# A change to a kernel

A Trainium2 kernel in raw Bass. Each change is traced through the code before it is run; then its result is given, and at the end why.

## The inputs

From the reference program:

~~~python
kernel_name = 'mk_xattn_ffn_d1_seqx_r8_74f95d'
~~~

The reference program's inputs, by name, type and shape:

~~~text
x: float32 [4, 256, 256]
itok_BxS_13_99985: int32 [4, 256]
ctx_2048: float32 [4, 256, 256]
L0_ffn_router_w: float32 [16, 256]
L0_ffn_e_bias: float32 [16]
L0_ffn_gate_up_proj: float32 [16, 192, 256]
L0_ffn_down_proj: float32 [16, 256, 96]
L0_ffn_shared_gate_w: float32 [96, 256]
L0_ffn_shared_up_w: float32 [96, 256]
L0_ffn_shared_down_w: float32 [256, 96]
~~~

## The kernel

This version passes the check below. Parts that the changes do not touch are left out, as marked.

~~~python
from contextlib import ExitStack
import concourse.bass as bass
from concourse import mybir
F32 = mybir.dt.float32
F32R = mybir.dt.float32r
I32 = mybir.dt.int32
U8 = mybir.dt.uint8
BF16 = mybir.dt.bfloat16
ALU = mybir.AluOpType
ACT = mybir.ActivationFunctionType
AX = mybir.AxisListType
P = 128
TOKENS = 1024
D = 256
KC = D // P
HALF = 512
HALVES = TOKENS // HALF
TT = HALF // P
E1 = 4
VOCAB = 12500
PER_EXPERT = VOCAB // E1
EPS = 1e-5
E2 = 16
TOP = 4
I = 96
CH = E2 * I // P
ITEMS = CH + 1
RW = I
SHK = P + I
# ... lines 30 to 36 stand in the diff
STAGE = 1024
SLOTS = 4
# ... lines 39 to 52 stand in the diff
        def sem(name):
            return ctx.enter_context(nc.semaphore(name))
        x = sb("x", [P, HALVES * TT, D])
        xt = sb("xt", [P, KC, TOKENS])
        stage = sb("stage", [P, SLOTS, STAGE])
        ctx_hi = sb("ctx_hi", [P, E1, KC, D], F32R)
        ctx_lo = sb("ctx_lo", [P, E1, KC, D], F32R)
        gu_hi = sb("gu_hi", [P, GU], F32R)
        gu_lo = sb("gu_lo", [P, GU], F32R)
        wd_hi = sb("wd_hi", [P, ITEMS, D], F32R)
        wd_lo = sb("wd_lo", [P, ITEMS, D], F32R)
        consts_sb = sb("consts_sb", [P, P + E2 + GROUPS])
        pick_rows = sb("pick_rows", [P, GROUPS, GROUP], F32R)
        warm = sb("warm", [P, HALF], BF16)
# ... lines 67 to 75 stand in the diff
        xn_lo = sb("xn_lo", [P, HALVES, KC, HALF], F32R)
        act_sb = sb("act_sb", [P, 2, HALF])
        prod = sb("prod", [P, 2, HALF])
        hid = sb("hid", [P, 2, HALF])
# ... lines 80 to 82 left out
        bias = sb("bias", [P, E2])
# ... lines 84 to 89 left out
        wsume = sb("wsume", [P, TT])
        winv = sb("winv", [P, TT])
        comb = sb("comb", [P, TT, E2])
        comb_parts = sb("comb_parts", [P, TT, 2 * E2], F32R)
# ... lines 94 to 100 stand in the diff
        ids_in, xt_in, bias_in, consts_in = sem("ids_in"), sem("xt_in"), sem("bias_in"), sem("consts_in")
        out_written = sem("out_written")
        w_hi, w_lo = sem("w_hi"), sem("w_lo")
# ... lines 104 to 110 stand in the diff
        h1_high = sem("h1_high")
        z_picked = sem("z_picked")
        x1_done = sem("x1_done")
        rw_done, logits_done, scored, combined, combt_done = sem("rw_done"), sem("logits_done"), sem("scored"), sem("combined"), sem("combt_done")
        gate_done, up_done, silu_done, prod_done = sem("gate_done"), sem("up_done"), sem("silu_done"), sem("prod_done")
        hid_done, hhi_done, hlo_done, down_done = sem("hid_done"), sem("hhi_done"), sem("hlo_done"), sem("down_done")
        acc_done, out_ready = sem("acc_done"), sem("out_ready")
        early = 8
        items = [(0, c) for c in range(early + 1)] + [(1, 0)]
        items += [(0, c) for c in range(early + 1, ITEMS)] + [(1, c) for c in range(1, ITEMS)]
# ... lines 121 to 130 stand in the diff
            if g == place[1, 0] - 2:
                side_order += [("n2", 1, 0, 4), ("n2", 1, 1, 5)]
            if g == place[1, 0] + 1:
                side_order += [("router", 1, 0, 5)]
            if g == place[1, 1] - 1:
                side_order += [("combt", 1, 0, 5)]
        side_at = {u[:3]: n for n, u in enumerate(side_order)}
        def wait_side_read(eng, b, n):
            before = [u for u in side_order[:n] if u[3] == b]
            if not before:
                return
            what, h, k, _ = before[-1]
            if what in ("n1", "n2"):
# ... lines 144 to 151 stand in the diff
                eng.wait_ge(prod_done, routed(place[h, k]))
            elif what == "router":
# ... lines 154 to 159 stand in the diff
            return I if c == 0 else P
        def gu_cols(c, k, up):
            if c == 0:
                at = k * SHK + up * P
                return slice(at, at + I)
            at = SH + (c - 1) * CW + (k * 2 + up) * P
            return slice(at, at + P)
        def outs(h):
            last = h == HALVES - 1
# ... lines 169 to 178 stand in the diff
            eng.wait_ge(h1_done if layer == 1 else x1_done, h * KC + m + 1)
        downs = [place[h, c] for h in range(HALVES) for c in range(ITEMS)]
        downs_at = {g: [g] for g in range(N)}
        downs_at[place[1, 0]] = []
# ... lines 183 to 186 left out
        def routed(g):
            return sum(c > 0 for _, c in items[:g + 1])
        def wait_down(eng, g):
            h, c = items[g]
            if c == ITEMS - 1:
                eng.wait_ge(acc_done, (h + 1) * KC)
# ... lines 193 to 201 stand in the diff
            if what == "ctx":
                e = at // (KC * D)
                st = st.rearrange("p (k f) -> p k f", k=KC)
                return ctx_d[:, e], st, ctx_hi[:, e], ctx_lo[:, e]
            if what == "gu":
                return gu_d[:, at:at + cols], st, gu_hi[:, at:at + cols], gu_lo[:, at:at + cols]
            if what == "wd0":
                st = stage[0:I, n % SLOTS, 0:cols]
                return wd0_d, st, wd_hi[0:I, 0], wd_lo[0:I, 0]
# ... lines 211 to 216 stand in the diff
            def load_piece(n):
                if n >= SLOTS:
                    sp.wait_ge(w_hi, n - SLOTS + 1)
                    sp.wait_ge(w_lo, n - SLOTS + 1)
                dram, st, _, _ = piece_aps(n)
                sp.dma_start(st, dram).then_inc(slot_in[n % SLOTS], 16)
            sp.dma_start(x[:, 0:TT // 2], x_d[:, 0:TT // 2]).then_inc(x_in[0], 16)
            sp.dma_start(x[:, TT // 2:TT], x_d[:, TT // 2:TT]).then_inc(x_in[1], 16)
            load_piece(0)
            sp.dma_start(consts_sb[:], consts_d).then_inc(consts_in, 16)
            for n in range(1, SLOTS):
# ... lines 228 to 238 stand in the diff
                    s = slice(h * HALF + t.start, h * HALF + t.stop)
                    sp.dma_start(out_d[:, k, s], xt[:, k, s]).then_inc(out_written, 16)
            for h in range(HALVES):
                write_output(h)
            sp.wait_ge(out_written, 16 * sum(len(outs(h)) for h in range(HALVES)))
        @block.gpsimd
        def _(pool):
            nc.gpsimd.memset(warm[:], 0.0).then_inc(warm_set, 1)
            nc.gpsimd.memset(power[:], -0.5).then_inc(consts, 1)
            nc.gpsimd.memset(biased[:, :, E2:], SENTINEL).then_inc(consts, 1)
            pool.wait_ge(consts, 2)
            def low_part(n):
# ... lines 251 to 275 stand in the diff
                act.wait_ge(slot_in[n % SLOTS], 16 * (n // SLOTS + 1))
                _, st, hi, _ = piece_aps(n)
                nc.scalar.activation(hi, st, ACT.Copy).then_inc(w_hi, 1)
            def x_high(what, h, k):
                act.wait_ge(side_done, side_at[what, h, k] + 1)
                if what == "n2":
                    act.wait_ge(z_done, (mixed[1, h, KC - 1] + 1) * E1)
                nc.scalar.activation(xn_hi[:, h, k], side_bank(what, h, k)[:], ACT.Copy).then_inc(xhi_done, 1)
            def first_z(n):
# ... lines 285 to 308 stand in the diff
                    nc.scalar.activation(x[:, at:at + TT // KC].rearrange("p t d -> p (t d)"),
                                         side_bank("x1", h, pair)[:], ACT.Copy).then_inc(x1_copied, 1)
            def router_logits(h):
                act.wait_ge(gate_done, place[h, 0] + 1)
                if h:
                    act.wait_ge(side_done, side_at["router", h - 1, 0] + 1)
                nc.scalar.activation(logits[RW:, :], gate_bank(place[h, 0])[RW:, :], ACT.Copy).then_inc(logits_done, 1)
            def silu_gate(g):
# ... lines 317 to 320 left out
                else:
                    act.wait_ge(h1_done, HALVES * KC)
                nc.scalar.activation(act_sb[0:w, g % 2], gate_bank(g)[0:w, :], ACT.Silu).then_inc(silu_done, 1)
            def hid_high(g):
                w = widths(items[g][1])
                act.wait_ge(hid_done, g + 1)
                if g in former:
                    wait_down(act, former[g])
                elif g < RING:
# ... lines 330 to 374 stand in the diff
                    x_high("n2", 1, 1)
                if g == place[1, 0] + 2:
                    score(1)
                if g == place[1, 0]:
                    router_logits(1)
                silu_gate(g)
                if g == 1:
# ... lines 382 to 390 stand in the diff
            def step(ins):
# ... lines 392 to 423 stand in the diff
                dve.wait_ge(side_done, side_at[what, h, k] + 1)
                nc.vector.tensor_tensor(xn_lo[:, h, k], side_bank(what, h, k)[:], xn_hi[:, h, k].bitcast(F32),
                                        ALU.subtract).then_inc(xlo_done, 1)
            def thresholds(h, experts=range(1, E1)):
                dve.wait_ge(ids_in, 16)
                for e in experts:
                    last = step(nc.vector.tensor_scalar(beyond[:, e - 1, h * HALF:(h + 1) * HALF],
                                                        ids[:, h * HALF:(h + 1) * HALF],
                                                        float(e * PER_EXPERT), None, ALU.is_ge))
                return last
            def pick(n, masked, experts=range(1, E1)):
                h = mixes[n][1]
                dve.wait_ge(z_first, n + 1)
                dve.wait_ge(dstep, masked)
                for e in experts:
                    dve.wait_ge(z_done, n * E1 + e + 1)
# ... lines 440 to 446 stand in the diff
                dve.wait_ge(z_silu, b + 1)
                last = step(nc.vector.tensor_tensor(hid[:, b % 2], act_sb[:, n % 2], prod[:, n % 2], ALU.mult))
                dve.wait_ge(dstep, last)
                nc.vector.tensor_scalar(h_hi[:, b], hid[:, b % 2], 1.0, None, ALU.mult).then_inc(h1_high, 1)
                dve.wait_ge(h1_high, b + 1)
                nc.vector.tensor_tensor(h_lo[:, b], hid[:, b % 2], h_hi[:, b].bitcast(F32),
                                        ALU.subtract).then_inc(h1_done, 1)
            def add_block_1(n):
                _, h, m = mixes[n]
                dve.wait_ge(xt_in, 16)
                dve.wait_ge(z_picked, (n + 1) * (E1 - 1))
                o = xt[:, m, h * HALF:(h + 1) * HALF]
                nc.vector.tensor_tensor(o, prod[:, n % 2], o, ALU.add).then_inc(x1_done, 1)
            def router_low_rows():
                n = gu_piece(0)
                dve.wait_ge(w_hi, n + 1)
                dve.wait_ge(w_lo, n + 1)
                hi, lo = (w[:, 0:SH].rearrange("p (k c) -> p k c", k=KC) for w in (gu_hi, gu_lo))
                nc.vector.tensor_copy(hi[:, :, RW + E2:RW + 2 * E2], lo[:, :, RW:RW + E2].bitcast(F32)).then_inc(rw_done, 1)
            def mark_best(h):
                dve.wait_ge(scored, h + 1)
                dve.wait_ge(consts, 2)
                dve.wait_ge(bias_in, 16)
                last = step(nc.vector.tensor_tensor(
                    biased[:, :, 0:E2], scores[:], bias[:].unsqueeze(1).to_broadcast([P, TT, E2]), ALU.add))
                dve.wait_ge(dstep, last)
                for t in range(TT):
                    last = step(nc.vector.max(best[:, t], biased[:, t, 0:E2]))
                dve.wait_ge(dstep, last)
                last = step(nc.vector.memset(best[:, :, TOP:], SENTINEL))
                dve.wait_ge(dstep, last)
                for t in range(TT):
                    last = step(nc.vector.match_replace(marked[:, t], best[:, t], biased[:, t], MARK))
                return last
            def normalise_scores(h, marks):
# ... lines 482 to 484 left out
                last = step(nc.vector.scalar_tensor_tensor(out=weight[:], in0=marked[:, :, 0:E2], scalar=MARK, in1=scores[:],
# ... lines 486 to 489 left out
                last = step(nc.vector.tensor_scalar(wsume[:], wsum[:], 1e-20, None, ALU.add))
                dve.wait_ge(dstep, last)
                last = step(nc.vector.reciprocal(winv[:], wsume[:]))
                dve.wait_ge(dstep, last)
                last = step(nc.vector.tensor_tensor(comb[:], weight[:], winv[:].unsqueeze(2).to_broadcast([P, TT, E2]), ALU.mult))
                dve.wait_ge(dstep, last)
                high, low = comb_parts[:, :, 0:E2], comb_parts[:, :, E2:]
                last = step(nc.vector.tensor_copy(high, comb[:]))
# ... lines 498 to 506 left out
                nc.vector.tensor_tensor(prod[:, g % 2], act_sb[:, g % 2], side_bank("spread", *items[g])[:], ALU.mult).then_inc(prod_done, 1)
            def hidden_2(g):
# ... lines 509 to 517 left out
                nc.vector.tensor_tensor(hid[0:w, g % 2], src, up_bank(g)[0:w, :], ALU.mult).then_inc(hid_done, 1)
            def hid_low(g):
                w = widths(items[g][1])
                dve.wait_ge(hhi_done, g + 1)
                nc.vector.tensor_tensor(h_lo[0:w, slot[g]], hid[0:w, g % 2], h_hi[0:w, slot[g]].bitcast(F32),
                                        ALU.subtract).then_inc(hlo_done, 1)
            def output(h):
                for n, (k, t) in enumerate(outs(h)):
                    dve.wait_ge(acc_done, h * KC + k + 1)
                    o = xt[:, k, h * HALF + t.start:h * HALF + t.stop]
                    nc.vector.tensor_tensor(o, acc[k][:, t], o, ALU.add).then_inc(out_ready, 1)
            for n, tiles in enumerate((range(TT // 2), range(TT // 2, TT))):
# ... lines 530 to 536 stand in the diff
            x_low("n1", 0, 1)
# ... lines 538 to 578 stand in the diff
                    x_low("n2", 1, 0)
                    x_low("n2", 1, 1)
                product(g)
# ... lines 582 to 584 left out
                if g == place[1, 1] + 1:
                    output(0)
                hid_low(g)
# ... lines 588 to 594 stand in the diff
                    normalise_scores(1, marks)
            output(1)
        @block.tensor
        def _(pe):
            def side_wait(what, h, c):
                u = side_at[what, h, c]
                b = side_order[u][3]
                wait_side_read(pe, b, u)
                return bank[b]
# ... lines 604 to 610 stand in the diff
                        if t == TT - 1:
# ... lines 612 to 625 stand in the diff
                    parts = [(xn_hi[:, h, k], xn_lo[:, h, k]) for k in range(KC)]
                else:
                    parts = [(h_hi[:, h * KC + k], h_lo[:, h * KC + k]) for k in range(KC)]
                def operands(k, low):
                    if layer == 1:
# ... lines 631 to 681 stand in the diff
                for t in range(TT):
                    ins = nc.tensor.matmul(b[:, t * E2:(t + 1) * E2], logits[RW:, t * P:(t + 1) * P],
                                           consts_sb[RW:, P:P + E2], start=True, stop=True)
                ins.then_inc(side_done, 1)
            def combine_transposes(h):
                pe.wait_ge(combined, h + 1)
                b = side_wait("combt", h, 0)
                for t in range(TT):
                    ins = nc.tensor.transpose(b[0:2 * E2, t * P:(t + 1) * P], comb_parts[:, t].bitcast(F32), consts_sb[:, 0:P])
                ins.then_inc(side_done, 1)
            def spread_weights(g):
                h, c = items[g]
                pe.wait_ge(pick_rows_set, 1)
                pe.wait_ge(combt_done, h + 1)
                b = side_wait("spread", h, c)
                rows = pick_rows[:, (c - 1) * P // GROUP:c * P // GROUP].rearrange("p g r -> p (g r)")
                nc.tensor.matmul(b[:], rows, combt[:, h], start=True, stop=True).then_inc(side_done, 1)
            def gate_or_up(g, up):
                h, c = items[g]
                w = widths(c)
                if h == 0:
                    n = gu_piece(c)
                    pe.wait_ge(w_hi, n + 1)
# ... lines 705 to 720 stand in the diff
                out = (up_bank if up else gate_bank)(g)
                for k in range(KC):
                    cols = gu_cols(c, k, up)
# ... lines 724 to 731 stand in the diff
                    ins = nc.tensor.matmul(out[0:rows, :], gu_hi[:, wide], xn_lo[:, h, k], start=False, stop=(k == KC - 1))
                ins.then_inc(up_done if up else gate_done, 1)
            def down(g, outputs=range(KC)):
                h, c = items[g]
                w = widths(c)
                if h == 0:
                    n = wd_piece(c)
# ... lines 739 to 745 stand in the diff
                for k in outputs:
                    cols = slice(k * P, (k + 1) * P)
                    pe.wait_ge(hhi_done, g + 1)
                    nc.tensor.matmul(acc[k][:], wd_lo[0:w, c, cols], hi, start=(c == 0), stop=False)
                    nc.tensor.matmul(acc[k][:], wd_hi[0:w, c, cols], hi, start=False, stop=False)
                    pe.wait_ge(hlo_done, g + 1)
                    ins = nc.tensor.matmul(acc[k][:], wd_hi[0:w, c, cols], lo, start=False, stop=(c == ITEMS - 1))
                    if c == ITEMS - 1:
                        ins.then_inc(acc_done, 1)
                if c < ITEMS - 1 and KC - 1 in outputs:
                    ins.then_inc(down_done, 1)
            pe.wait_ge(warm_set, 1)
            for _ in range(WARM_UP):
                nc.tensor.matmul(bank[7][:], warm[:, 0:P], warm[:], start=True, stop=True)
# ... lines 760 to 780 stand in the diff
                    x1_transposes(1, 1)
                if g == place[1, 0] - 2:
                    norm_transposes("n2", 3, 1)
                if g == place[1, 0] + 1:
                    router(1)
# ... lines 786 to 793 left out
def kernel(**inputs):
# ... lines 795 to 799 left out
    gate = gup[:, :I, :].reshape(E2 * I, D)
    up = gup[:, I:, :].reshape(E2 * I, D)
    def feature_major(*mats):
        return np.stack([m.T.reshape(KC, P, m.shape[0]).transpose(1, 0, 2) for m in mats], axis=2)
    router = a["L0_ffn_router_w"]
# ... lines 805 to 808 left out
    for part in range(2):
# ... lines 810 to 829 left out
~~~

## The check

Each version is built for the chip and then run in the instruction-level simulator with its race detector on. The run must end, and the outputs must be finite and agree with the reference within bounds. A version can fail by a data race, a semaphore race, a deadlock, NaN or inf, wrong values, a read of memory that it has not written, or a refusal by the build. The simulator fills memory that was never written with NaN and refuses most reads of bytes that still belong to an earlier tile.

## Change 1, to the kernel above

~~~diff
--- before.py
+++ after.py
@@ -30,7 +30,7 @@
 SH = KC * SHK
 CW = 2 * KC * P
 GU = SH + CH * CW
-WARM_UP = 12
+WARM_UP = 20
 LAG = 2
 SENTINEL = -3.0e38
 MARK = 3.0e38
@@ -39,14 +39,19 @@
 GROUP = 32
 GROUPS = E2 * I // GROUP
 RING = HALVES * KC
+NORMS = 2 * HALVES
+BY_VECTOR = ((0, 2), (0, 2), (0, 1), (0, 2))
 def weight_pieces():
     pieces = [("ctx", e * KC * D, KC * D) for e in range(E1)]
-    pieces += [("gu", 0, SH)] + [("gu", c, STAGE) for c in range(SH, GU, STAGE)]
-    pieces += [("wd0", 0, D)] + [("wd", c, STAGE) for c in range(0, CH * D, STAGE)]
+    pieces += [("gu", 0, SH), ("gu", SH, STAGE), ("wd0", 0, D)]
+    for c in range(0, CH, STAGE // D):
+        pieces += [("wd", c * D, STAGE)]
+        pieces += [("gu", SH + at * CW, STAGE) for at in range(c + 2, min(c + 6, CH), STAGE // CW)]
     return pieces
 def build(nc, x_d, xt_d, ids_d, ctx_d, bias_d, gu_d, wd0_d, wd_d, consts_d, out_d):
     pieces = weight_pieces()
-    last_piece = {what: n for n, (what, _, _) in enumerate(pieces)}
+    piece_at = {(what, at): n for n, (what, at, _) in enumerate(pieces)}
+    early_pieces = 9
     with ExitStack() as ctx:
         def sb(name, shape, dt=F32):
             return ctx.enter_context(nc.sbuf_tensor(name, shape, dt))
@@ -67,9 +72,10 @@
         ids = sb("ids", [P, TOKENS], I32)
         beyond = sb("beyond", [P, E1 - 1, TOKENS], U8)
         stats = sb("stats", [P, TT, 6])
-        meanvar = sb("meanvar", [P, TT, 2])
-        vareps = sb("vareps", [P, TT])
-        rstd = sb("rstd", [P, TT])
+        meanvar = sb("meanvar", [P, NORMS, TT, 2])
+        vareps = sb("vareps", [P, NORMS, TT])
+        rstd = sb("rstd", [P, NORMS, TT])
+        shift = sb("shift", [P, NORMS, TT])
         power = sb("power", [P, TT])
         xn = sb("xn", [P, TT, D])
         xn_hi = sb("xn_hi", [P, HALVES, KC, HALF], F32R)
@@ -94,7 +100,7 @@
         combt = sb("combt", [P, HALVES, HALF], F32R)
         bank = [ctx.enter_context(nc.psum_tensor(f"bank{n}", [P, HALF], F32)) for n in range(8)]
         work = bank[0:4]
-        side = bank[4:6]
+        first_ring = bank[0:4] + bank[6:8]
         acc = bank[6:8]
         x_in = [sem(f"x_in{n}") for n in range(3)]
         slot_in = [sem(f"slot_in{s}") for s in range(SLOTS)]
@@ -104,7 +110,9 @@
         consts, warm_set = sem("consts"), sem("warm_set")
         combt_zero, pick_rows_set, x1_copied = sem("combt_zero"), sem("pick_rows_set"), sem("x1_copied")
         dstep = sem("dstep")
-        varied, powered, normed = sem("varied"), sem("powered"), sem("normed")
+        varied, powered, shifted = sem("varied"), sem("powered"), sem("shifted")
+        normed_v, normed_a = sem("normed_v"), sem("normed_a")
+        x1_turned = sem("x1_turned")
         side_done = sem("side_done")
         xhi_done, xlo_done = sem("xhi_done"), sem("xlo_done")
         z_done, z_first, z_silu, h1_done = sem("z_done"), sem("z_first"), sem("z_silu"), sem("h1_done")
@@ -121,10 +129,11 @@
         N = len(items)
         place = {item: g for g, item in enumerate(items)}
         side_order = [("n1", 0, 0, 4), ("n1", 0, 1, 5), ("n1", 1, 0, 4), ("n1", 1, 1, 5),
-                      ("x1", 0, 0, 6), ("x1", 0, 1, 7), ("n2", 0, 0, 4), ("n2", 0, 1, 5),
-                      ("router", 0, 0, 5), ("combt", 0, 0, 5)]
+                      ("n2", 0, 0, 4), ("n2", 0, 1, 5), ("router", 0, 0, 5), ("combt", 0, 0, 5)]
         for g in range(1, N):
-            if items[g][1] > 0:
+            if g == 2:
+                side_order += [("spread", *items[1], 5)]
+            if g > 1 and items[g][1] > 0:
                 side_order += [("spread", *items[g], 4 + g % 2)]
             if g == 2:
                 side_order += [("x1", 1, 0, 4), ("x1", 1, 1, 5)]
@@ -144,8 +153,6 @@
                 count = (HALVES * KC if what == "n2" else 0) + h * KC + k + 1
                 eng.wait_ge(xhi_done, count)
                 eng.wait_ge(xlo_done, count)
-            elif what == "x1" and h == 0:
-                eng.wait_ge(normed, TT * (HALVES + h + 1))
             elif what == "x1":
                 eng.wait_ge(x1_copied, k + 1)
             elif what == "spread":
@@ -154,6 +161,24 @@
                 eng.wait_ge(scored, h + 1)
             else:
                 eng.wait_ge(combt_done, h + 1)
+        ring_order = [("z", n, e) for n in range(6) for e in range(E1)]
+        ring_order += [("z", 6, 0), ("z", 6, 1), ("x1", 0, 0), ("x1", 0, 1), ("z", 6, 2), ("z", 6, 3)]
+        ring_order += [("z", 7, 0), ("z", 7, 1), ("gate", 0, 0), ("up", 0, 0), ("z", 7, 2), ("z", 7, 3)]
+        ring_at = {u: n for n, u in enumerate(ring_order)}
+        def ring_bank(what, n, e):
+            return first_ring[ring_at[what, n, e] % len(first_ring)]
+        def wait_ring_read(eng, what, n, e):
+            at = ring_at[what, n, e] - len(first_ring)
+            if at < 0:
+                return
+            what, n, e = ring_order[at]
+            if what == "z" and e == 0:
+                eng.wait_ge(z_first, n + 1)
+            elif what == "z":
+                eng.wait_ge(z_picked, n * (E1 - 1) + e)
+            elif what == "x1":
+                eng.wait_ge(normed_v, (HALVES + 1) * TT // 2)
+                eng.wait_ge(normed_a, (HALVES + 1) * TT // 2)
         def side_bank(what, h, c):
             return bank[side_order[side_at[what, h, c]][3]]
         def widths(c):
@@ -169,10 +194,10 @@
             parts = [2 if last and k == KC - 1 else 1 for k in range(KC)]
             return [(k, slice(n * HALF // parts[k], (n + 1) * HALF // parts[k])) for k in range(KC) for n in range(parts[k])]
         def gu_piece(c):
-            return last_piece["ctx"] + 1 + (0 if c == 0 else 1 + (c - 1) * CW // STAGE)
+            return piece_at["gu", 0 if c == 0 else SH + (c - 1) * CW // STAGE * STAGE]
         def wd_piece(c):
-            return last_piece["wd0"] + (0 if c == 0 else 1 + (c - 1) * D // STAGE)
-        mixes = [(1, 0, 0), (1, 0, 1), (1, 1, 0), (2, 0, 0), (2, 0, 1), (1, 1, 1), (2, 1, 0), (2, 1, 1)]
+            return piece_at["wd0", 0] if c == 0 else piece_at["wd", (c - 1) * D // STAGE * STAGE]
+        mixes = [(layer, h, m) for layer in (1, 2) for h in range(HALVES) for m in range(KC)]
         mixed = {mix: n for n, mix in enumerate(mixes)}
         def wait_mixed(eng, n):
             layer, h, m = mixes[n]
@@ -193,9 +218,9 @@
             else:
                 eng.wait_ge(down_done, downs.index(g) + 1 - h)
         def gate_bank(g):
-            return acc[0] if g == 0 else work[2 * ((g + 1) % 2)]
+            return work[2 * ((g + 1) % 2)]
         def up_bank(g):
-            return acc[1] if g == 0 else work[2 * ((g + 1) % 2) + 1]
+            return work[2 * ((g + 1) % 2) + 1]
         def piece_aps(n):
             what, at, cols = pieces[n]
             st = stage[:, n % SLOTS, 0:cols]
@@ -211,6 +236,15 @@
             hi = wd_hi[:, 1:, :].rearrange("p c d -> p (c d)")[:, at:at + cols]
             lo = wd_lo[:, 1:, :].rearrange("p c d -> p (c d)")[:, at:at + cols]
             return wd_d[:, at:at + cols], st, hi, lo
+        def tile_to_norm(n, t):
+            if n != HALVES:
+                return x[:, n % HALVES * TT + t]
+            at = t % (TT // KC) * D
+            return ring_bank("x1", 0, t // (TT // KC))[:, at:at + D]
+        def wait_normed(eng, n, t):
+            mine = t in BY_VECTOR[n]
+            before = sum((u in BY_VECTOR[n]) == mine for u in range(t))
+            eng.wait_ge(normed_v if mine else normed_a, n * TT // 2 + before + 1)
         block = ctx.enter_context(nc.Block())
         @block.sync
         def _(sp):
@@ -228,11 +262,10 @@
                 load_piece(n)
             sp.dma_start(x[:, TT:], x_d[:, TT:]).then_inc(x_in[2], 16)
             sp.dma_start(ids[:], ids_d.partition_broadcast(P)).then_inc(ids_in, 16)
+            sp.dma_start(xt[:], xt_d).then_inc(xt_in, 16)
+            sp.dma_start(bias[:], bias_d.partition_broadcast(P)).then_inc(bias_in, 16)
             for n in range(SLOTS, len(pieces)):
                 load_piece(n)
-                if n == 6:
-                    sp.dma_start(xt[:], xt_d).then_inc(xt_in, 16)
-                    sp.dma_start(bias[:], bias_d.partition_broadcast(P)).then_inc(bias_in, 16)
             def write_output(h):
                 for n, (k, t) in enumerate(outs(h)):
                     sp.wait_ge(out_ready, h * KC + n + 1)
@@ -251,25 +284,32 @@
                 pool.wait_ge(w_hi, n + 1)
                 pool.wait_ge(slot_in[n % SLOTS], 16 * (n // SLOTS + 1))
                 _, st, hi, lo = piece_aps(n)
-                nc.gpsimd.tensor_tensor(lo, st, hi.bitcast(F32), ALU.subtract).then_inc(w_lo, 1)
-            def rstd_of(n, cols=slice(0, TT)):
-                pool.wait_ge(varied, n + 1)
-                if n >= 2:
-                    pool.wait_ge(normed, TT * (n - 1))
-                nc.gpsimd.tensor_tensor(rstd[:, cols], vareps[:, cols], power[:, cols], ALU.pow).then_inc(powered, 1)
+                if pieces[n][2] < STAGE:
+                    nc.gpsimd.tensor_tensor(lo, st, hi.bitcast(F32), ALU.subtract).then_inc(w_lo, 1)
+                    return
+                for part in range(2):
+                    s = slice(part * STAGE // 2, (part + 1) * STAGE // 2)
+                    ins = nc.gpsimd.tensor_tensor(lo[:, s], st[:, s], hi[:, s].bitcast(F32), ALU.subtract)
+                ins.then_inc(w_lo, 1)
+            def rstd_of(n, count, cols=slice(0, TT)):
+                pool.wait_ge(varied, count)
+                nc.gpsimd.tensor_tensor(rstd[:, n, cols], vareps[:, n, cols], power[:, cols], ALU.pow).then_inc(powered, 1)
             nc.gpsimd.memset(combt[:].bitcast(F32), 0.0).then_inc(combt_zero, 1)
-            rstd_of(0, slice(0, TT // 2))
-            rstd_of(1, slice(TT // 2, TT))
+            rstd_of(0, 1, slice(0, TT // 2))
+            rstd_of(0, 2, slice(TT // 2, TT))
             for n in range(E1):
                 low_part(n)
-            rstd_of(2)
-            for n in range(E1, len(pieces)):
-                if n == last_piece["wd"] - 1:
-                    rstd_of(3)
-                low_part(n)
+            rstd_of(1, 3)
             pool.wait_ge(consts_in, 16)
             nc.gpsimd.tensor_copy(pick_rows[:], consts_sb[:, P + E2:].unsqueeze(2).to_broadcast([P, GROUPS, GROUP])).then_inc(pick_rows_set, 1)
-            rstd_of(4)
+            for n in range(E1, early_pieces):
+                low_part(n)
+            rstd_of(2, 4)
+            low_part(early_pieces)
+            low_part(early_pieces + 1)
+            rstd_of(3, 5)
+            for n in range(early_pieces + 2, len(pieces)):
+                low_part(n)
         @block.scalar
         def _(act):
             def high_part(n):
@@ -285,24 +325,35 @@
                 act.wait_ge(z_done, n * E1 + 1)
                 if n >= 2:
                     wait_mixed(act, n - 2)
-                nc.scalar.activation(prod[:, n % 2], work[0][:], ACT.Copy).then_inc(z_first, 1)
+                nc.scalar.activation(prod[:, n % 2], ring_bank("z", n, 0)[:], ACT.Copy).then_inc(z_first, 1)
+            def apply_norm(n, tiles=range(TT)):
+                act.wait_ge(shifted, n + 2 if n > 0 or tiles[0] > 0 else 1)
+                if n > 0:
+                    what, hh = [("n1", 0), ("n1", 1), ("n2", 0)][n - 1]
+                    act.wait_ge(side_done, side_at[what, hh, 1] + 1)
+                for t in tiles:
+                    if t not in BY_VECTOR[n]:
+                        nc.scalar.activation(xn[:, t], tile_to_norm(n, t), ACT.Identity, bias=shift[:, n, t:t + 1],
+                                             scale=rstd[:, n, t:t + 1]).then_inc(normed_a, 1)
             def silu_z(n):
                 act.wait_ge(z_picked, (n + 1) * (E1 - 1))
                 if n >= 2:
-                    wait_mixed(act, max(k for k in range(n) if mixes[k][0] == 1 and k % 2 == n % 2))
+                    wait_mixed(act, n - 2)
                 nc.scalar.activation(act_sb[:, n % 2], prod[:, n % 2], ACT.Silu).then_inc(z_silu, 1)
             def score(h):
+                nc.scalar.preload_act_table(ACT.Sigmoid)
                 act.wait_ge(side_done, side_at["router", h, 0] + 1)
                 if h:
                     act.wait_ge(combined, h)
                 nc.scalar.activation(scores[:].rearrange("p t e -> p (t e)"),
                                      side_bank("router", h, 0)[:, 0:TT * E2], ACT.Sigmoid).then_inc(scored, 1)
+                nc.scalar.preload_act_table(ACT.Silu)
             def combine_rows(h):
                 act.wait_ge(combt_zero, 1)
                 act.wait_ge(side_done, side_at["combt", h, 0] + 1)
                 nc.scalar.activation(combt[0:2 * E2, h], side_bank("combt", h, 0)[0:2 * E2, :], ACT.Copy).then_inc(combt_done, 1)
             def copy_x1(h):
-                act.wait_ge(normed, HALVES * TT)
+                act.wait_ge(normed_v, HALVES * TT // 2)
                 for pair in range(KC):
                     act.wait_ge(side_done, side_at["x1", h, pair] + 1)
                     at = h * TT + pair * (TT // KC)
@@ -330,45 +381,42 @@
                     act.wait_ge(z_done, (mixed[2, g // KC, KC - 1] + 1) * E1)
                 nc.scalar.activation(h_hi[0:w, slot[g]], hid[0:w, g % 2], ACT.Copy).then_inc(hhi_done, 1)
             nc.scalar.preload_act_table(ACT.Silu)
+            apply_norm(0, range(TT // 2))
             high_part(0)
+            apply_norm(0, range(TT // 2, TT))
             high_part(1)
-            high_part(2)
             x_high("n1", 0, 0)
             x_high("n1", 0, 1)
+            high_part(2)
             high_part(3)
             first_z(0)
+            apply_norm(1)
+            silu_z(0)
+            first_z(1)
             x_high("n1", 1, 0)
             x_high("n1", 1, 1)
-            high_part(4)
-            silu_z(0)
-            high_part(5)
-            first_z(1)
-            high_part(6)
             silu_z(1)
             first_z(2)
-            high_part(7)
-            high_part(8)
+            high_part(4)
             silu_z(2)
             first_z(3)
-            high_part(9)
-            high_part(10)
+            high_part(5)
+            silu_z(3)
             first_z(4)
-            high_part(11)
-            high_part(12)
-            high_part(13)
+            high_part(6)
+            high_part(7)
             first_z(5)
-            high_part(14)
-            silu_z(5)
-            for n in range(15, len(pieces)):
-                high_part(n)
+            high_part(8)
+            first_z(6)
+            apply_norm(2)
+            first_z(7)
             x_high("n2", 0, 0)
             x_high("n2", 0, 1)
-            first_z(6)
             router_logits(0)
             silu_gate(0)
             score(0)
             hid_high(0)
-            first_z(7)
+            late_pieces = {1: 9, 2: 10, 3: 11, 5: 12, 6: 13, 7: 14}
             for g in range(1, N):
                 if g == place[1, 0] - 1:
                     x_high("n2", 1, 0)
@@ -382,9 +430,13 @@
                     combine_rows(0)
                 if g == 2:
                     copy_x1(1)
+                if g in late_pieces:
+                    high_part(late_pieces[g])
                 if g == place[1, 1] - 1:
                     combine_rows(1)
                 hid_high(g)
+                if g == 5:
+                    apply_norm(3)
         @block.vector
         def _(dve):
             steps = [0]
@@ -392,32 +444,31 @@
                 steps[0] += 1
                 ins.then_inc(dstep, 1)
                 return steps[0]
-            def tile_to_norm(n, t):
-                if n != HALVES:
-                    return x[:, n % HALVES * TT + t]
-                at = t % (TT // KC) * D
-                return side_bank("x1", n - HALVES, t // (TT // KC))[:, at:at + D]
             def tile_stats(n, t):
                 if n > HALVES:
                     dve.wait_ge(x1_copied, t // (TT // KC) + 1)
                 elif n == HALVES:
-                    dve.wait_ge(side_done, side_at["x1", n - HALVES, t // (TT // KC)] + 1)
+                    dve.wait_ge(x1_turned, t // (TT // KC) + 1)
                 step(nc.vector.bn_stats(stats[:, t], tile_to_norm(n, t)))
-            def layer_norm_vars(tiles=range(TT)):
+            def layer_norm_vars(n, tiles=range(TT)):
                 dve.wait_ge(dstep, steps[0])
                 for t in tiles:
-                    step(nc.vector.bn_aggr(meanvar[:, t], stats[:, t]))
+                    step(nc.vector.bn_aggr(meanvar[:, n, t], stats[:, t]))
                 dve.wait_ge(dstep, steps[0])
                 s = slice(tiles[0], tiles[-1] + 1)
-                nc.vector.tensor_scalar(vareps[:, s], meanvar[:, s, 1], EPS, None, ALU.add).then_inc(varied, 1)
+                nc.vector.tensor_scalar(vareps[:, n, s], meanvar[:, n, s, 1], EPS, None, ALU.add).then_inc(varied, 1)
             def layer_norm_apply(n, tiles=range(TT)):
                 dve.wait_ge(powered, n + 2 if n > 0 or tiles[0] > 0 else 1)
+                s = slice(tiles[0], tiles[-1] + 1)
+                nc.vector.scalar_tensor_tensor(out=shift[:, n, s], in0=meanvar[:, n, s, 0], scalar=-1.0, in1=rstd[:, n, s],
+                                               op0=ALU.mult, op1=ALU.mult).then_inc(shifted, 1)
                 if n > 0:
                     what, hh = [("n1", 0), ("n1", 1), ("n2", 0)][n - 1]
                     dve.wait_ge(side_done, side_at[what, hh, 1] + 1)
                 for t in tiles:
-                    nc.vector.tensor_scalar(xn[:, t], tile_to_norm(n, t), meanvar[:, t, 0:1], rstd[:, t:t + 1],
-                                            ALU.subtract, ALU.mult).then_inc(normed, 1)
+                    if t in BY_VECTOR[n]:
+                        nc.vector.tensor_scalar(xn[:, t], tile_to_norm(n, t), meanvar[:, n, t, 0:1], rstd[:, n, t:t + 1],
+                                                ALU.subtract, ALU.mult).then_inc(normed_v, 1)
             def x_low(what, h, k):
                 n = (HALVES * KC if what == "n2" else 0) + h * KC + k
                 dve.wait_ge(xhi_done, n + 1)
@@ -440,7 +491,7 @@
                     if e > 1:
                         dve.wait_ge(z_picked, n * (E1 - 1) + e - 1)
                     nc.vector.copy_predicated(prod[:, n % 2], beyond[:, e - 1, h * HALF:(h + 1) * HALF],
-                                              work[e][:]).then_inc(z_picked, 1)
+                                              ring_bank("z", n, e)[:]).then_inc(z_picked, 1)
             def hidden_1(n):
                 _, h, m = mixes[n]
                 b = h * KC + m
@@ -530,7 +581,7 @@
                 dve.wait_ge(x_in[n], 16)
                 for t in tiles:
                     tile_stats(0, t)
-                layer_norm_vars(tiles)
+                layer_norm_vars(0, tiles)
             for n, tiles in enumerate((range(TT // 2), range(TT // 2, TT))):
                 layer_norm_apply(0, tiles)
             x_low("n1", 0, 0)
@@ -538,41 +589,43 @@
             dve.wait_ge(x_in[2], 16)
             for t in range(TT):
                 tile_stats(1, t)
-            layer_norm_vars()
+            layer_norm_vars(1)
             masked = [thresholds(0)]
+            pick(0, masked[0], [1])
             layer_norm_apply(1)
-            pick(0, masked[0])
+            pick(0, masked[0], [2, 3])
+            hidden_1(0)
             x_low("n1", 1, 0)
             x_low("n1", 1, 1)
-            hidden_1(0)
-            for e in range(1, E1):
-                pick(1, masked[0], [e])
-                last = thresholds(1, [e])
-            masked.append(last)
+            pick(1, masked[0])
+            masked.append(thresholds(1))
             hidden_1(1)
             pick(2, masked[1])
             hidden_1(2)
-            router_low_rows()
-            for n in (3, 4):
+            pick(3, masked[1])
+            hidden_1(3)
+            for n in (4, 5):
                 pick(n, masked[0])
                 add_block_1(n)
-            pick(5, masked[1], [1])
+                if n == 4:
+                    router_low_rows()
+            pick(6, masked[1], [1])
             for t in range(TT):
                 tile_stats(2, t)
-            layer_norm_vars()
-            pick(5, masked[1], [2, 3])
+            layer_norm_vars(2)
+            pick(6, masked[1], [2])
             layer_norm_apply(2)
-            hidden_1(5)
+            pick(6, masked[1], [3])
+            add_block_1(6)
             x_low("n2", 0, 0)
             x_low("n2", 0, 1)
-            pick(6, masked[1])
-            add_block_1(6)
+            pick(7, masked[1], [1])
             hidden_2(0)
             hid_low(0)
+            pick(7, masked[1], [2])
             marks = mark_best(0)
-            pick(7, masked[1], [1])
             normalise_scores(0, marks)
-            pick(7, masked[1], [2, 3])
+            pick(7, masked[1], [3])
             add_block_1(7)
             for g in range(1, N):
                 if g == place[1, 0] - 1:
@@ -588,7 +641,7 @@
                 if g == 4:
                     for t in range(TT):
                         tile_stats(3, t)
-                    layer_norm_vars()
+                    layer_norm_vars(3)
                 if g == 5:
                     layer_norm_apply(3)
                 if g == place[1, 0] + 2:
@@ -604,7 +657,7 @@
             def norm_transposes(what, n, h):
                 banks = [side_wait(what, h, k) for k in range(KC)]
                 for t in range(TT):
-                    pe.wait_ge(normed, TT * n + t + 1)
+                    wait_normed(pe, n, t)
                     for k in range(KC):
                         ins = nc.tensor.transpose(banks[k][:, t * P:(t + 1) * P], xn[:, t, k * P:(k + 1) * P],
                                                   consts_sb[:, 0:P])
@@ -612,14 +665,18 @@
                             ins.then_inc(side_done, 1)
             def x1_transposes(h, pair):
                 pe.wait_ge(x1_done, (h + 1) * KC)
-                b = side_wait("x1", h, pair)
+                if h == 0:
+                    wait_ring_read(pe, "x1", 0, pair)
+                    b = ring_bank("x1", 0, pair)
+                else:
+                    b = side_wait("x1", h, pair)
                 for t in range(TT // KC):
                     at = h * HALF + (pair * (TT // KC) + t) * P
                     for k in range(KC):
                         ins = nc.tensor.transpose(b[:, t * D + k * P:t * D + (k + 1) * P], xt[:, k, at:at + P],
                                                   consts_sb[:, 0:P])
-                ins.then_inc(side_done, 1)
-            def mix(n, between=lambda: None, after=0, late=False):
+                ins.then_inc(x1_turned if h == 0 else side_done, 1)
+            def mix(n, between={}):
                 layer, h, m = mixes[n]
                 f = slice(m * P, (m + 1) * P)
                 if layer == 1:
@@ -631,51 +688,26 @@
                         pe.wait_ge(xlo_done if low else xhi_done, h * KC + k + 1)
                     else:
                         pe.wait_ge(h1_done if low else h1_high, h * KC + k + 1)
-                def bank_read(e):
-                    if n > 0 and e == 0:
-                        pe.wait_ge(z_first, n)
-                    elif n > 0:
-                        pe.wait_ge(z_picked, (n - 1) * (E1 - 1) + e)
                 def term(e, k, a, b, start=False, stop=False):
-                    return nc.tensor.matmul(work[e][:], (ctx_hi, ctx_lo)[a][:, e, k, f], parts[k][b], start=start, stop=stop)
-                if layer == 2 and m == 0:
-                    for e in range(E1):
-                        if e == 0:
-                            operands(0, False)
-                        bank_read(e)
-                        term(e, 0, 1, 0, start=True)
-                        term(e, 0, 0, 0)
-                        if e == 0:
-                            operands(0, True)
-                        term(e, 0, 0, 1)
-                    between()
-                    operands(1, False)
-                    groups = [range(E1)] if late else [[e] for e in range(E1)]
-                    for group in groups:
-                        for e in group:
-                            term(e, 1, 1, 0)
-                            term(e, 1, 0, 0)
-                        if group[0] == 0:
-                            operands(1, True)
-                        for e in group:
-                            term(e, 1, 0, 1, stop=True).then_inc(z_done, 1)
-                    return
+                    return nc.tensor.matmul(ring_bank("z", n, e)[:], (ctx_hi, ctx_lo)[a][:, e, k, f], parts[k][b],
+                                            start=start, stop=stop)
                 for e in range(E1):
                     if n == 0:
                         pe.wait_ge(w_hi, e + 1)
-                        pe.wait_ge(w_lo, e + 1)
-                    bank_read(e)
+                    wait_ring_read(pe, "z", n, e)
                     for k in range(KC):
                         if e == 0:
                             operands(k, False)
-                        term(e, k, 1, 0, start=(k == 0))
-                        term(e, k, 0, 0)
+                        term(e, k, 0, 0, start=(k == 0))
+                        if n == 0 and k == 0:
+                            pe.wait_ge(w_lo, e + 1)
+                        term(e, k, 1, 0)
                         if e == 0:
                             operands(k, True)
                         ins = term(e, k, 0, 1, stop=(k == KC - 1))
                     ins.then_inc(z_done, 1)
-                    if e == after:
-                        between()
+                    if e in between:
+                        between[e]()
             def router(h):
                 pe.wait_ge(logits_done, h + 1)
                 b = side_wait("router", h, 0)
@@ -705,16 +737,15 @@
                     pe.wait_ge(w_lo, n + 1)
                 if c == 0:
                     pe.wait_ge(rw_done, 1)
-                    pe.wait_ge(xhi_done, (HALVES + h + 1) * KC)
-                    pe.wait_ge(xlo_done, (HALVES + h + 1) * KC)
-                if g == 1 and not up:
+                if g == 0:
+                    wait_ring_read(pe, "up" if up else "gate", 0, 0)
+                elif g == 1 and not up:
                     pe.wait_ge(z_first, len(mixes))
-                    pe.wait_ge(z_picked, len(mixes) * (E1 - 1) - 2)
-                elif g == 2 and not up:
-                    pe.wait_ge(z_picked, len(mixes) * (E1 - 1))
-                elif g > 2 and up:
+                elif g == 1:
+                    pe.wait_ge(z_picked, (len(mixes) - 1) * (E1 - 1) + 1)
+                elif up:
                     pe.wait_ge(hid_done, g - 1)
-                elif g > 2:
+                else:
                     pe.wait_ge(silu_done, g - 1)
                     if items[g - 2][1] == 0:
                         pe.wait_ge(logits_done, items[g - 2][0] + 1)
@@ -724,8 +755,10 @@
                     wide = slice(cols.start, cols.start + P) if c == 0 and not up else cols
                     rows = wide.stop - wide.start
                     if c == 0:
+                        pe.wait_ge(xhi_done, (HALVES + h) * KC + k + 1)
                         nc.tensor.matmul(out[0:rows, :], gu_hi[:, wide], xn_hi[:, h, k], start=(k == 0), stop=False)
                         nc.tensor.matmul(out[0:w, :], gu_lo[:, cols], xn_hi[:, h, k], start=False, stop=False)
+                        pe.wait_ge(xlo_done, (HALVES + h) * KC + k + 1)
                     else:
                         nc.tensor.matmul(out[:], gu_lo[:, cols], xn_hi[:, h, k], start=(k == 0), stop=False)
                         nc.tensor.matmul(out[:], gu_hi[:, cols], xn_hi[:, h, k], start=False, stop=False)
@@ -739,7 +772,7 @@
                     pe.wait_ge(w_hi, n + 1)
                     pe.wait_ge(w_lo, n + 1)
                 if g == 0:
-                    pe.wait_ge(logits_done, 1)
+                    pe.wait_ge(z_picked, len(mixes) * (E1 - 1))
                 elif c == 0:
                     pe.wait_ge(out_ready, h * KC)
                 hi, lo = h_hi[0:w, slot[g]], h_lo[0:w, slot[g]]
@@ -760,21 +793,20 @@
             pe.wait_ge(consts_in, 16)
             norm_transposes("n1", 0, 0)
             mix(0)
-            mix(1, lambda: norm_transposes("n1", 1, 1))
-            for n in range(2, 5):
+            mix(1, {1: lambda: norm_transposes("n1", 1, 1)})
+            for n in range(2, 6):
                 mix(n)
-            mix(5, lambda: (x1_transposes(0, 0), x1_transposes(0, 1)), 1)
-            mix(6, lambda: norm_transposes("n2", 2, 0), late=True)
-            gate_or_up(0, False)
-            gate_or_up(0, True)
-            router(0)
-            mix(7)
+            mix(6, {1: lambda: (x1_transposes(0, 0), x1_transposes(0, 1))})
+            mix(7, {0: lambda: norm_transposes("n2", 2, 0),
+                    1: lambda: (gate_or_up(0, False), gate_or_up(0, True), router(0))})
             for g in range(1, N):
                 gate_or_up(g, False)
+                if g == 2:
+                    spread_weights(1)
+                gate_or_up(g, True)
                 if g == 1:
                     combine_transposes(0)
-                gate_or_up(g, True)
-                if items[g][1] > 0:
+                elif items[g][1] > 0:
                     spread_weights(g)
                 if g == 2:
                     x1_transposes(1, 0)
~~~

### Trace

1. Hunks in order.
- Constants: WARM_UP 20, NORMS=4, BY_VECTOR; weight pieces reordered, `piece_at` and `early_pieces` added.
- meanvar, vareps and rstd gain a norm index; new `shift`.
- `first_ring` = banks 0-3, 6, 7. `normed` splits into normed_v/normed_a; `shifted` and `x1_turned` are new.
- `side_order` loses x1 of half 0 and moves spread(1) to g=2; `ring_order` and its waits are added.
- `gu_piece`, `wd_piece`, the order of `mixes`, and gate/up banks for g=0.
- SP moves xt and bias forward. Pool splits low parts and moves rstd_of.
- ACT gains `apply_norm`, table preloads and `late_pieces`. DVE writes shift and has a new order.
- PE: waits, mix, gate_or_up, down(0), the top-level order.

2. Pieces. CH=12, SH=448, CW=512. The list is 0-3 ctx, 4 gu0, 5 gu(c1,2), 6 wd0, 7 wd(1-4), 8 gu(3,4), 9 gu(5,6), 10 wd(5-8), 11 gu(7,8), 12 gu(9,10), 13 wd(9-12), 14 gu(11,12): 15 in all. `gu_piece(3)` looks up SH+1024, which is at=2. `wd_piece(5)` looks up 1024, which is c=4. ACT converts 0-8 early and 9-14 at g=1,2,3,5,6,7, in order. Every lookup has a key.

3. Can piece traffic block? high_part(12) at g=5 needs load 12, hence w_lo>=9, from low_part(8). high_part(14) needs w_lo>=11, from low_part(10), which comes before `rstd_of(3, 5)`. low_part(11) waits behind varied=5, which DVE gives at g=4; PE first needs piece 11 at c=7, g=7. Piece 10 serves down(5), later than g=4. No cycle.

4. Split low part: only the second half increments w_lo. Pieces of 1024 columns are gu and wd, whose `lo` and `st` are 2-D, so `lo[:, s]` halves columns; ctx has 512 and takes the return path. Does the one increment cover the first half? The Trainium skill's GPSIMD page says each core starts N+1 after its share of N, and completion needs all eight cores. Both halves give a core the same partitions, so completion of the second covers the first.

5. Ring positions: z6,0=24 (bank0), z6,1=25 (bank1), x1,0,0=26 (bank2), x1,0,1=27 (bank3), z6,2=28 (bank6), z6,3=29 (bank7), z7,0=30 (bank0), z7,1=31 (bank1), gate=32 (bank2), up=33 (bank3), z7,2=34 (bank6), z7,3=35 (bank7). `gate_bank(0)` is work[2], `up_bank(0)` work[3]: they match. PE issues mix(6) e0,e1,x1,x1,e2,e3, then mix(7) e0, n2, e1, gate, up, router, e2, e3: the same order.

6. Ring release. First trip: z1,0 at 4 has no predecessor; z1,2 at 6 waits z_first>=1. Middle: x1,0,0 at 26 follows z5,0 and waits z_first>=6; x1,0,1 waits z_picked>=16. Last: z7,2 follows z6,2, z_picked>=20. gate(0) follows x1 and waits normed_v>=6 and normed_a>=6, the totals after norms 0-2. gate(1) takes bank0 with z_first>=8, up(1) bank1 with z_picked>=22, down(0) banks 6 and 7 with z_picked>=24. For g=2 the banks are 2 and 3: silu_done>=1 with logits_done>=1, and hid_done>=1. All readers are covered.

7. Two readers of x1: do ACT and DVE meet in one bank? BY_VECTOR[2]=(0,1), so DVE applies tiles 0,1 (bank2) and ACT tiles 2,3 (bank3). DVE's bn_stats on bank3 precede varied, powered and `shifted`, and ACT waits shifted>=4. The PSUM page makes even read/read overlap a collision; here the banks differ and the order is held.

8. Norm counts. varied is 1,2,3,4,5 for 0a,0b,1,2,3; rstd_of waits the same; DVE waits powered>=n+2; ACT waits shifted>=n+2. For n=2, t=1 PE waits normed_v>=6, for t=2 normed_a>=5: right. shift=-mean*rstd and Identity gives rstd*x+shift, the same value. shift and rstd are written before `shifted` passes, rstd through DVE's wait on powered. xn is overwritten only after side_done of the previous norm on both engines.

9. Of the normed semaphores copy_x1(1) waits only normed_v>=4. Does ACT's own reading of x[:,5] and x[:,7] race with it? Those reads are far earlier on the ACT queue, strict FIFO, and by then ACT has waited for side_done of transposes that themselves waited on normed_a. Closed.

10. Early cross-engine order. ACT apply_norm(0) needs shifted 1, from DVE after powered 1, which Pool produces before any low_part. DVE pick(0,[1]) needs first_z(0); layer_norm_apply(1) needs rstd_of(1,3), after low_part(3), whose high_part(3) precedes first_z(0). ACT apply_norm(1) waits shifted 3, then silu_z(0) waits z_picked 3 from pick(0,[2,3]). PE emits n1 for half 1 after mix(1) e1, banks 6 and 7, no wait. No cycle. mixes 0-3 equal b, so `z_silu, b + 1` agrees with silu order.

11. x1 transposes wait x1_done>=2, from add_block_1(4),(5), which need z_done no higher than 24. DVE pick(6,[1]) needs z_done 26, issued before them. Then tile_stats, vars, pick(6,[2]) with PE e2; apply(2) waits powered 4, after low_part(8), whose high_part(8) precedes first_z(6). first_z(7) needs z7,0, issued before the n2 transposes. gate(0) then waits xhi 5,6 and xlo 5,6, supplied by x_high and x_low. rw_done arrives at n==4, from piece 4.

12. Later side order: n2, router, combt, then at g=2 spread(1) bank5, spread(2) bank4, x1(1,0) bank4, x1(1,1) bank5. PE gives gate(2), spread(1), up(2), spread(2), x1: equal. spread(1) waits combt_done>=1; x1(1,0) waits prod_done>=2 and product(2) needs silu_gate(2), which ACT issues before copy_x1(1). gate(2) needs silu_done 1 only. hid_high(1) needs product(1), released by spread(1). No cycle. apply_norm(3) at g=5 needs shifted 5, powered 5, after low_part(10) and g=4 stats; the transposes come at g=7.

13. Overwrites under the new mix order: h_hi slot 0 waits z_done>=24 for mix 5; g=2 waits 32; xn_hi half 0 waits 8, half 1 waits 16. prod by first_z(6) waits x1_done>=1, first_z(7) x1_done>=2. mix(0) now starts with the hi term and takes w_lo before the lo term; start remains on the first matmul. Each split semaphore has one incrementing engine. SBUF growth is under 200 bytes.

14. Weighing: no fault was found. Omitted lines inside product, hidden_2 and the end of the PE loop were not visible. The riskiest access is the gate/up of g=0 overwriting banks 2 and 3 after reads by two engines, closed by `eng.wait_ge(normed_a, (HALVES + 1) * TT // 2)` beside its normed_v twin. The forecast is a pass.

Verdict before the run: it passes the check (chance of passing: 86 in 100).

### Result

The version passed the check. It also gave the right result on a Trainium2 chip.

## Why change 1 passed

A near version failed with a data race:

~~~text
PsumBankConflict: PSUM bank conflict (core 0): Activation READ(bank2) and the earlier DVE READ(bank2) both use PSUM bank 2, partitions 0-31, and nothing orders them: the earlier instruction is DVE instruction #82 and engine Activation is only synchronized with DVE instructions through #81.
[cut]
~~~

From that version to this one (the hunks that bear on the fault; 3 others are left out):

~~~diff
--- before.py
+++ after.py
@@ -41,5 +41,5 @@
 RING = HALVES * KC
 NORMS = 2 * HALVES
-BY_VECTOR = (0, 2)
+BY_VECTOR = ((0, 2), (0, 2), (0, 1), (0, 2))
 def weight_pieces():
     pieces = [("ctx", e * KC * D, KC * D) for e in range(E1)]
@@ -243,8 +243,7 @@
             return ring_bank("x1", 0, t // (TT // KC))[:, at:at + D]
         def wait_normed(eng, n, t):
-            if t in BY_VECTOR:
-                eng.wait_ge(normed_v, n * len(BY_VECTOR) + BY_VECTOR.index(t) + 1)
-            else:
-                eng.wait_ge(normed_a, n * (TT - len(BY_VECTOR)) + t // 2 + 1)
+            mine = t in BY_VECTOR[n]
+            before = sum((u in BY_VECTOR[n]) == mine for u in range(t))
+            eng.wait_ge(normed_v if mine else normed_a, n * TT // 2 + before + 1)
         block = ctx.enter_context(nc.Block())
         @block.sync
@@ -334,5 +333,5 @@
                     act.wait_ge(side_done, side_at[what, hh, 1] + 1)
                 for t in tiles:
-                    if t not in BY_VECTOR:
+                    if t not in BY_VECTOR[n]:
                         nc.scalar.activation(xn[:, t], tile_to_norm(n, t), ACT.Identity, bias=shift[:, n, t:t + 1],
                                              scale=rstd[:, n, t:t + 1]).then_inc(normed_a, 1)
@@ -468,5 +467,5 @@
                     dve.wait_ge(side_done, side_at[what, hh, 1] + 1)
                 for t in tiles:
-                    if t in BY_VECTOR:
+                    if t in BY_VECTOR[n]:
                         nc.vector.tensor_scalar(xn[:, t], tile_to_norm(n, t), meanvar[:, n, t, 0:1], rstd[:, n, t:t + 1],
                                                 ALU.subtract, ALU.mult).then_inc(normed_v, 1)
~~~

The delicate place is norm 2, whose input still lies in PSUM. `tile_to_norm` sends tiles 0 and 1 to ring position 26 (bank 2), tiles 2 and 3 to position 27 (bank 3). `BY_VECTOR[2]` is `(0, 1)`, so DVE applies only bank 2 and ACT only bank 3. DVE's `bn_stats` reads of bank 3 come before ACT's reads through `varied`, `powered` and `shifted` (ACT waits for 4).

The near version used `(0, 2)` for every norm. DVE then applied tile 0 and ACT tile 1 of the same bank 2. ACT's wait on `shifted` covers DVE only through the `shift` instruction; DVE's `tensor_scalar` on tile 0 comes after it and ACT waits for nothing later. The message fits: ACT is synchronized through #81 and the unordered DVE read is #82. That #81 is the `shift` write and #82 the tile 0 apply is likely; the message names no source line.

The deciding rule is in the message and in the Trainium skill's PSUM page: two engines may not use one bank and quadrant together, two reads included. `wait_normed` recounts each tile's position among its engine's tiles, so the PE waits match the new split.

The trace in hindsight. The forecast was right, and step 7 decided it: it asked about two readers of one bank and closed the question by the tile split.

Step 10, "PE emits n1 for half 1 after mix(1) e1, banks 6 and 7, no wait": these transposes use banks 4 and 5 and wait for `xhi_done` and `xlo_done` 1 and 2; banks 6 and 7 hold z(1,0) and z(1,1).

Step 12, "gate(2) needs silu_done 1 only": it also waits for `logits_done` 1, as step 6 says.

Step 13, "SBUF growth is under 200 bytes": 96 + 48 + 48 + 64 = 256 bytes per partition.

Step 14 names left-out lines of `product`, `hidden_2` and the PE loop; the pass settles the doubt about them for the simulator, and the correct chip run is separate evidence.

To carry over. When elementwise work on tiles in PSUM is split between VectorE and ScalarE, map each tile to its bank and check that no bank is read by both engines without a wait, reads against reads included. A semaphore raised before an engine's read does not cover that read.
